# A change to a kernel

A Trainium2 kernel in Tile for eight cores. Each change is traced through the code before it is run; then its result is given, and at the end why.

## The inputs

From the reference program:

~~~python
kernel_name = 'mk_prb_d1_jaxref_r4_476f96'
~~~

The reference program's inputs, by name, type and shape, before any split over the cores:

~~~text
L0_attn_u: bfloat16 [1, 2048, 512]
L0_attn_in_proj_w: bfloat16 [2320, 512]
L0_attn_conv_w: bfloat16 [1280, 4]
L0_attn_conv_b: bfloat16 [1280]
L0_attn_dt_bias: bfloat16 [16]
L0_attn_A_log: bfloat16 [16]
L0_attn_D_skip: bfloat16 [16]
L0_attn_norm_w: bfloat16 [1024]
L0_attn_out_proj_w: bfloat16 [512, 1024]
L0_ffn_w_gate_router: bfloat16 [8, 512]
L0_ffn_w_gate_proj: bfloat16 [8, 192, 512]
L0_ffn_w_up_proj: bfloat16 [8, 192, 512]
L0_ffn_w_down_proj: bfloat16 [8, 512, 192]
~~~

## The kernel

This version passes the check below. Lines that stand in the diff are not repeated here, as marked.

~~~python
# ... lines 1 to 4 stand in the diff
from concourse.libnrt import (
    PhysicalAddress,
    get_dma_mask_from_physical,
    logical_to_physical_core_id,
)
bf16 = mybir.dt.bfloat16
f32 = mybir.dt.float32
u32 = mybir.dt.uint32
ET = mybir.EngineType
AF = mybir.ActivationFunctionType
OP = mybir.AluOpType
GROUPS = [list(range(8))]
PSUM = bass.MemoryType.PSUM
def input_shard_spec():
    return {}
def phys_of(arm, r):
    lg = arm.logical - arm.logical % 8 + r
# ... lines 22 to 109 stand in the diff
        WDB = sb.tile([128, 8, 512], bf16, name="WDB")
        SP.dma_start_transpose(out=WDB[:].rearrange("p e d -> p (e d)")[:, None, :], in_=wd_f[:, 64:192])
        WO = sb.tile([128, 8, 512], bf16, name="WO")
# ... lines 113 to 136 stand in the diff
        xc = sb.tile([128, 4, 259], bf16, name="xc")
        sq = sb.tile([128, 4, 259], bf16, name="sq")
        for k in range(4):
            V.tensor_tensor(out=xc[:, k, :], in0=xT[:, k, 13:272], in1=mean_ps[:, 0:259], op=OP.subtract)
            S.activation(out=sq[:, k, :], in_=xc[:, k, :], func=AF.Square)
        var_ps = ps.tile([128, 512], f32, tag="mm", name="var_ps")
        for k in range(4):
            T.matmul(var_ps[:, 0:259], lhsT=o512, rhs=sq[:, k, :], start=k == 0, stop=k == 3)
        rstd = sb.tile([128, 259], f32, name="rstd")
        S.activation(out=rstd[:], in_=var_ps[:, 0:259], func=AF.Ln, bias=epsc[:, 0:1])
        S.activation(out=rstd[:], in_=rstd[:], func=AF.Exp, scale=-0.5)
        V.tensor_scalar(out=rstd[:, 0:3], in0=rstd[:, 0:3], scalar1=flag[:, 0:1], scalar2=None, op0=OP.mult)
        xn = sb.tile([128, 4, 259], bf16, name="xn")
        for k in range(4):
# ... lines 151 to 212 stand in the diff
        for tt in range(2):
            T.transpose(btp[:, tt * 128 : tt * 128 + 128], BC[:, 0, tt * 128 : tt * 128 + 128], ident)
        V.tensor_copy(out=Btok[:].rearrange("p t n -> p (t n)"), in_=btp[:])
        cbp = pst.tile([128, 512], f32, tag="t", name="cbp")
# ... lines 217 to 350 stand in the diff
            cc.wait_inc(cc.sems[0], inc, acquire=[rcv[:]])
# ... lines 352 to 417 stand in the diff
~~~

## The check

Each version is built for the chip and then run in the instruction-level simulator with its race detector on. The run must end, and the outputs must be finite and agree with the reference within bounds. A version can fail by a data race, a semaphore race, a deadlock, NaN or inf, wrong values, a read of memory that it has not written, or a refusal by the build. The simulator fills memory that was never written with NaN and refuses most reads of bytes that still belong to an earlier tile. Tile gives a tile its slot at its first write; tiles of one tag take their slots in the order in which the code first writes them, while other ready work may be reordered; a deadlock over slots is found when the kernel is built.

## Change 1, to the kernel above

~~~diff
--- before.py
+++ after.py
@@ -1,4 +1,3 @@
-from contextlib import ExitStack
 import ml_dtypes
 import numpy as np
 from concourse import bass, mybir
@@ -22,88 +21,75 @@
     return logical_to_physical_core_id(lg, arm.node_id_4, trn_type="TRN2")
 def consts():
     i = np.arange(128)
-    cb = np.zeros((128, 4, 128), np.float32)
-    cb[:, 0] = np.eye(128)
-    cb[:, 1] = 1.0 / 512
-    cb[:, 2] = i[:, None] <= i[None, :]
-    cb[:, 3] = i[:, None] > i[None, :]
-    cf = np.zeros((128, 2 * 128 + 8), np.float32)
-    cf[:, 0:128] = i[:, None] <= i[None, :]
-    cf[:, 128:256] = 1.0
-    cf[:, 256:264] = np.arange(8)
-    sel = np.zeros((8, 12, 128), np.float32)
-    for j in range(12):
-        for p in range(128):
-            sel[(128 * j + p) // 192, j, p] = 1.0
+    cb = np.zeros((128, 648), np.float32)
+    cb[:, 0:128] = np.eye(128)
+    cb[:, 128:256] = 1.0 / 512
+    cb[:, 256:384] = i[:, None] <= i[None, :]
+    cb[:, 384:512] = 1.0
+    cb[:, 640:648] = np.arange(8)
     flag = np.ones((8, 128), np.float32)
     flag[0] = 0.0
-    b = ml_dtypes.bfloat16
-    return cb.astype(b), cf, sel.astype(b), flag
+    return cb.astype(ml_dtypes.bfloat16), flag
 def kernel(tc, ins, outs):
     nc = tc.nc
     V, S, G, T, SP = nc.vector, nc.scalar, nc.gpsimd, nc.tensor, nc.sync
     x = ins["L0_attn_u"][0]
     win = ins["L0_attn_in_proj_w"]
     out = outs[0][0]
-    cbn, cfn, seln, flagn = consts()
+    cbn, flagn = consts()
     cb_d = nc.inline_tensor(cbn, name="cb_d")
-    cf_d = nc.inline_tensor(cfn, name="cf_d")
-    sel_d = nc.inline_tensor(seln, name="sel_d")
     flag_d = nc.inline_tensor(flagn, name="flag_d")
     with (
         tc.sbuf_pool(name="sb", bufs=1) as sb,
         tc.sbuf_pool(name="wk", bufs=3) as wk,
-        ExitStack() as early_stack,
-        ExitStack() as late_stack,
+        tc.tile_pool(name="dram", bufs=1, space=bass.MemoryType.DRAM) as dr,
         tc.tile_pool(name="ps", bufs=4, space=PSUM) as ps,
         tc.tile_pool(name="pst", bufs=2, space=PSUM) as pst,
         tc.tile_pool(name="acc", bufs=2, space=PSUM) as accp,
+        tc.manual_schedule(engines={ET.Activation}),
     ):
-        ea = early_stack.enter_context(tc.sbuf_pool(name="ea", bufs=1))
+        S.preload_act_table_set("natural_log_exp_and_others")
         pid = SP.partition_id()
+        cb = sb.tile([128, 648], bf16, name="cb")
+        S.dma_start(out=cb[:], in_=cb_d[:])
+        ident, o512, tri, ones = (cb[:, i * 128 : i * 128 + 128] for i in range(4))
+        iota8 = cb[:, 640:648]
+        cw = sb.tile([128, 10, 4], bf16, name="cw")
+        S.dma_start(out=cw[:], in_=ins["L0_attn_conv_w"].rearrange("(m p) k -> p m k", p=128))
         xT = sb.tile([128, 4, 272], bf16, name="xT")
         SP.dma_start_transpose(out=xT[:, :, 16:272], in_=x[bass.ds(pid * 256, 256), :])
         SP.dma_start_transpose(out=xT[:, :, 0:16], in_=x[bass.ds(((pid + 7) % 8) * 256 + 240, 16), :])
         flag = sb.tile([128, 1], f32, name="flag")
         SP.dma_start(out=flag[:], in_=flag_d[bass.ds(pid, 1), :].rearrange("a p -> p a"))
-        cb = sb.tile([128, 4, 128], bf16, name="cb")
-        S.dma_start(out=cb[:], in_=cb_d[:])
-        ident, o512, tri, upp = cb[:, 0, :], cb[:, 1, :], cb[:, 2, :], cb[:, 3, :]
-        cf = sb.tile([128, 264], f32, name="cf")
-        S.dma_start(out=cf[:], in_=cf_d[:])
-        triF, onesF, iota8 = cf[:, 0:128], cf[:, 128:256], cf[:, 256:264]
-        cw = sb.tile([128, 10, 4], bf16, name="cw")
-        S.dma_start(out=cw[:], in_=ins["L0_attn_conv_w"].rearrange("(m p) k -> p m k", p=128))
         bcl = sb.tile([128, 3, 16], bf16, name="bcl")
-        for i, n in enumerate(["L0_attn_dt_bias", "L0_attn_A_log", "L0_attn_D_skip"]):
+        for i, n in enumerate(["L0_attn_dt_bias", "L0_attn_A_log"]):
             G.dma_start(out=bcl[:, i, :], in_=ins[n][None, :].to_broadcast([128, 16]))
-        cbias = sb.tile([128, 2], bf16, name="cbias")
-        with nc.allow_non_contiguous_dma(reason="small"):
-            G.dma_start(out=cbias[:], in_=ins["L0_attn_conv_b"][1024:1280].rearrange("(m p) -> p m", p=128))
-        cbrow = sb.tile([1, 1024], bf16, name="cbrow")
-        G.dma_start(out=cbrow[:], in_=ins["L0_attn_conv_b"][None, 0:1024])
+        wr = sb.tile([8, 512], bf16, name="wr")
+        G.dma_start(out=wr[:], in_=ins["L0_ffn_w_gate_router"][:])
+        cbias = sb.tile([128, 10], bf16, name="cbias")
+        Dcol = sb.tile([128, 8], bf16, name="Dcol")
         nw = sb.tile([128, 8], bf16, name="nw")
         with nc.allow_non_contiguous_dma(reason="small"):
+            G.dma_start(out=cbias[:], in_=ins["L0_attn_conv_b"].rearrange("(m p) -> p m", p=128))
+            for i in range(2):
+                G.dma_start(out=Dcol[64 * i : 64 * i + 64, :],
+                            in_=ins["L0_attn_D_skip"].rearrange("(m t) -> t m", t=2)[i : i + 1, :].to_broadcast([64, 8]))
             G.dma_start(out=nw[:], in_=ins["L0_attn_norm_w"].rearrange("(m p) -> p m", p=128))
-        wr = sb.tile([8, 512], bf16, name="wr")
-        G.dma_start(out=wr[:], in_=ins["L0_ffn_w_gate_router"][:])
-        sel = sb.tile([8, 12, 128], bf16, name="sel")
-        G.dma_start(out=sel[:], in_=sel_d[:])
-        xres = sb.tile([128, 2, 512], bf16, name="xres")
-        def wT(name, src, r0, r1, sb=sb):
+        def wT(name, src, r0, r1):
             t = sb.tile([128, 4, r1 - r0], bf16, name=name)
             SP.dma_start_transpose(out=t[:], in_=src[r0:r1, :])
             return t
         W1 = wT("W1", win, 2048, 2320)
-        WX = [wT(f"WX{i}", win, 1024 + 512 * i, 1536 + 512 * i, ea) for i in range(2)]
-        WZ = [wT(f"WZ{i}", win, 512 * i, 512 * i + 512, ea) for i in range(2)]
-        SP.dma_start(out=xres[:], in_=x[bass.ds(pid * 256, 256), :].rearrange("(t p) d -> p t d", p=128))
+        WX = [wT(f"WX{i}", win, 1024 + 512 * i, 1536 + 512 * i) for i in range(2)]
+        WZ = wT("WZ", win, 0, 1024)
+        xres = sb.tile([128, 2, 512], bf16, name="xres")
         wg_f = ins["L0_ffn_w_gate_proj"].rearrange("e f d -> (e f) d")
         wu_f = ins["L0_ffn_w_up_proj"].rearrange("e f d -> (e f) d")
         WG, WU = [], []
-        for i in range(4):
-            WG.append(wT(f"WG{i}", wg_f, 384 * i, 384 * i + 384))
-            WU.append(wT(f"WU{i}", wu_f, 384 * i, 384 * i + 384))
+        for i in range(2):
+            WG.append(wT(f"WG{i}", wg_f, 768 * i, 768 * i + 768))
+            WU.append(wT(f"WU{i}", wu_f, 768 * i, 768 * i + 768))
+        SP.dma_start(out=xres[:], in_=x[bass.ds(pid * 256, 256), :].rearrange("(t p) d -> p t d", p=128))
         wd_f = ins["L0_ffn_w_down_proj"].rearrange("e d f -> (e d) f")
         WDA = sb.tile([128, 8, 512], bf16, name="WDA")
         SP.dma_start_transpose(out=WDA[:].rearrange("p e d -> p (e d)")[:, None, :], in_=wd_f[:, 0:128])
@@ -113,24 +99,20 @@
         SP.dma_start_transpose(out=WO[:], in_=ins["L0_attn_out_proj_w"][:])
         cwf = sb.tile([128, 10, 4], f32, name="cwf")
         V.tensor_copy(out=cwf[:], in_=cw[:])
-        bcf = sb.tile([128, 3, 16], f32, name="bcf")
-        V.tensor_copy(out=bcf[:], in_=bcl[:])
-        onesb = sb.tile([1, 128], bf16, name="onesb")
-        V.memset(onesb[:], 1.0)
-        dg = ea.tile([128, 10, 4, 128], bf16, name="dg")
-        for m in [8, 9]:
-            for k in range(4):
-                V.tensor_scalar(out=dg[:, m, k, :], in0=ident, scalar1=cwf[:, m, k : k + 1], scalar2=None, op0=OP.mult)
-        for m in range(8):
-            for k in range(4):
-                G.tensor_scalar(out=dg[:, m, k, :], in0=ident, scalar1=cwf[:, m, k : k + 1], scalar2=1.0, op0=OP.mult, op1=OP.mult)
-        DI = ea.tile([128, 16, 128], bf16, name="DI")
-        for h in range(16):
-            G.tensor_scalar(out=DI[:, h, :], in0=ident, scalar1=bcf[:, 2, h : h + 1], scalar2=1.0, op0=OP.mult, op1=OP.mult)
         epsc = sb.tile([128, 1], f32, name="epsc")
         V.memset(epsc[:], 1e-5)
         mhalf = sb.tile([128, 1], f32, name="mhalf")
         V.memset(mhalf[:], -0.5)
+        dg = sb.tile([128, 10, 4, 128], bf16, name="dg")
+        def mkdg(m, eng):
+            for k in range(4):
+                c = cwf[:, m, k : k + 1]
+                if eng is S:
+                    S.activation(out=dg[:, m, k, :], in_=ident, func=AF.Copy, scale=c)
+                else:
+                    eng.tensor_scalar(out=dg[:, m, k, :], in0=ident, scalar1=c, scalar2=1.0, op0=OP.mult, op1=OP.mult)
+        for m, e in ((8, V), (9, S), (0, V), (1, S)):
+            mkdg(m, e)
         mean_ps = ps.tile([128, 512], f32, tag="mm", name="mean_ps")
         for k in range(4):
             T.matmul(mean_ps[:, 0:259], lhsT=o512, rhs=xT[:, k, 13:272], start=k == 0, stop=k == 3)
@@ -151,62 +133,133 @@
             V.tensor_tensor(out=xn[:, k, :], in0=xc[:, k, :], in1=rstd[:], op=OP.mult)
         def tok(tt, k):
             return xn[:, k, 3 + tt * 128 : 131 + tt * 128]
+        bcf = sb.tile([128, 2, 16], f32, name="bcf")
+        V.tensor_copy(out=bcf[:], in_=bcl[:, 0:2, :])
+        eA = sb.tile([128, 16], f32, name="eA")
+        S.activation(out=eA[:], in_=bcf[:, 1, :], func=AF.Exp)
         dps = pst.tile([128, 512], f32, tag="t", name="dps")
         for tt in range(2):
             for k in range(4):
                 T.matmul(dps[:, tt * 16 : tt * 16 + 16], lhsT=tok(tt, k), rhs=W1[:, k, 256:272], start=k == 0, stop=k == 3)
-        dv = sb.tile([128, 6, 2, 16], f32, name="dv")
-        u_, a_, dt_, dA, cs_, w2 = (dv[:, i] for i in range(6))
-        V.tensor_tensor(out=u_, in0=dps[:, 0:32].rearrange("p (t h) -> p t h", t=2), in1=bcf[:, 0:1, :].to_broadcast([128, 2, 16]), op=OP.add)
-        V.tensor_scalar(out=a_, in0=u_, scalar1=-1.0, scalar2=None, op0=OP.mult)
-        V.tensor_tensor(out=a_, in0=u_, in1=a_, op=OP.max)
+        dv = sb.tile([128, 10, 32], f32, name="dv")
+        u_, a_, dt_, dl_, cs_, bs_, w2_, w2p, r2, dec_ = (dv[:, i, :] for i in range(10))
+        def th(a):
+            return a.rearrange("p (t h) -> p t h", t=2)
+        V.tensor_tensor(out=th(u_), in0=th(dps[:, 0:32]), in1=bcf[:, 0:1, :].to_broadcast([128, 2, 16]), op=OP.add)
+        V.scalar_tensor_tensor(out=a_, in0=u_, scalar=-1.0, in1=u_, op0=OP.mult, op1=OP.max)
         S.activation(out=a_, in_=a_, func=AF.Exp, scale=-1.0)
         S.activation(out=a_, in_=a_, func=AF.Ln, bias=1.0)
         V.scalar_tensor_tensor(out=dt_, in0=u_, scalar=0.0, in1=a_, op0=OP.max, op1=OP.add)
-        eA = sb.tile([128, 16], f32, name="eA")
-        S.activation(out=eA[:], in_=bcf[:, 1, :], func=AF.Exp)
-        for tt in range(2):
-            V.scalar_tensor_tensor(out=dA[:, tt, :], in0=dt_[:, tt, :], scalar=-1.0, in1=eA[:], op0=OP.mult, op1=OP.mult)
+        dAb = sb.tile([128, 32], bf16, name="dAb")
+        V.scalar_tensor_tensor(out=th(dAb[:]), in0=th(dt_), scalar=-1.0, in1=eA[:].unsqueeze(1).to_broadcast([128, 2, 16]), op0=OP.mult, op1=OP.mult)
+        V.tensor_scalar(out=dl_, in0=dt_, scalar1=1e-30, scalar2=None, op0=OP.max)
+        S.activation(out=dl_, in_=dl_, func=AF.Ln)
         cps = pst.tile([128, 512], f32, tag="t", name="cps")
-        dA2 = dA.rearrange("p t h -> p (t h)")
-        T.matmul(cps[:, 0:32], lhsT=triF, rhs=dA2, start=True, stop=True)
-        T.matmul(cps[:, 32:64], lhsT=onesF, rhs=dA2, start=True, stop=True)
-        cs2 = cs_.rearrange("p t h -> p (t h)")
-        V.tensor_copy(out=cs2, in_=cps[:, 0:32])
-        ex = sb.tile([128, 4, 2, 16], f32, name="ex")
-        e_, dec_, Dt = ex[:, 0], ex[:, 1], ex[:, 2]
-        S.activation(out=e_.rearrange("p t h -> p (t h)"), in_=cps[:, 0:32], func=AF.Exp)
-        S.activation(out=Dt.rearrange("p t h -> p (t h)"), in_=cps[:, 32:64], func=AF.Exp)
-        V.tensor_tensor(out=cs2, in0=cps[:, 32:64], in1=cs2, op=OP.subtract)
-        S.activation(out=dec_.rearrange("p t h -> p (t h)"), in_=cs2, func=AF.Exp)
-        V.tensor_tensor(out=w2, in0=dt_, in1=dec_, op=OP.mult)
-        E = [ea.tile([128, 16, 128], bf16, name=f"E{i}") for i in range(2)]
-        for tt in range(2):
-            for q in range(4):
-                sps = ps.tile([128, 512], f32, tag="mm", name="sps")
-                for i in range(4):
-                    h = 4 * q + i
-                    dU = wk.tile([128, 128], bf16, name="dU", bufs=6)
-                    V.tensor_scalar(out=dU[:], in0=upp, scalar1=dA[:, tt, h : h + 1], scalar2=None, op0=OP.mult)
-                    T.matmul(sps[:, i * 128 : i * 128 + 128], lhsT=dU[:], rhs=tri, start=True, stop=True)
-                S.activation(out=E[tt][:, 4 * q : 4 * q + 4, :].rearrange("p h l -> p (h l)"), in_=sps[:], func=AF.Exp)
-        raw = ea.tile([128, 10, 259], bf16, name="raw")
+        T.matmul(cps[:, 0:32], lhsT=tri, rhs=dAb[:], start=True, stop=True)
+        T.matmul(cps[:, 32:64], lhsT=ones, rhs=dAb[:], start=True, stop=True)
+        V.tensor_tensor(out=bs_, in0=dl_, in1=cps[:, 0:32], op=OP.subtract)
+        V.tensor_copy(out=cs_, in_=cps[:, 0:32])
+        V.tensor_tensor(out=r2, in0=cps[:, 32:64], in1=cs_, op=OP.subtract)
+        eb = sb.tile([128, 32], bf16, name="eb")
+        S.activation(out=eb[:], in_=cps[:, 0:32], func=AF.Exp)
+        Dt = sb.tile([128, 2, 16], f32, name="Dt")
+        S.activation(out=Dt[:].rearrange("p t h -> p (t h)"), in_=cps[:, 32:64], func=AF.Exp)
+        S.activation(out=dec_, in_=r2, func=AF.Exp)
+        V.tensor_tensor(out=w2_, in0=dt_, in1=dec_, op=OP.mult)
+        V.tensor_tensor(out=w2p[:, 0:16], in0=w2_[:, 0:16], in1=Dt[:, 1, :], op=OP.mult)
+        V.tensor_copy(out=w2p[:, 16:32], in_=w2_[:, 16:32])
+        etp = pst.tile([16, 256], bf16, tag="t", name="etp")
+        for tt in range(2):
+            T.transpose(etp[:, tt * 128 : tt * 128 + 128], eb[:, tt * 16 : tt * 16 + 16], ident)
+        eT = sb.tile([16, 256], bf16, name="eT")
+        V.tensor_copy(out=eT[:], in_=etp[:])
+        e_d = dr.tile([16, 256], bf16, name="e_d")
+        G.dma_start(out=e_d[:], in_=eT[:])
+        Ce = sb.tile([128, 16, 256], bf16, name="Ce")
+        G.dma_start(out=Ce[:], in_=e_d[:].unsqueeze(0).to_broadcast([128, 16, 256]))
+        WrT = sb.tile([128, 4, 9], bf16, name="WrT")
+        wrp = pst.tile([128, 4, 8], bf16, tag="t", name="wrp")
+        for k in range(4):
+            T.transpose(wrp[:, k, :], wr[:, k * 128 : k * 128 + 128], ident[0:8, 0:8])
+        V.tensor_copy(out=WrT[:, :, 0:8], in_=wrp[:])
+        V.memset(WrT[:, :, 8:9], 1.0 / 512)
+        rps = pst.tile([128, 512], f32, tag="t", name="rps")
+        for k in range(4):
+            T.matmul(rps[:, 0:8], lhsT=o512, rhs=WrT[:, k, 0:8], start=k == 0, stop=k == 3)
+        for tt in range(2):
+            c0 = 8 + tt * 10
+            for k in range(4):
+                T.matmul(rps[:, c0 : c0 + 9], lhsT=xT[:, k, 16 + tt * 128 : 144 + tt * 128], rhs=WrT[:, k, :], start=k == 0, stop=k == 3)
+            for k in range(4):
+                T.matmul(rps[:, c0 + 9 : c0 + 10], lhsT=sq[:, k, 3 + tt * 128 : 131 + tt * 128], rhs=o512[:, 0:1], start=k == 0, stop=k == 3)
+        rs = sb.tile([128, 64], f32, name="rs")
+        V.tensor_copy(out=rs[:, 0:28], in_=rps[:, 0:28])
+        rr = rs[:, 8:28].rearrange("p (t c) -> p t c", t=2)
+        rt = sb.tile([128, 2, 64], f32, name="rt")
+        ix = sb.tile([128, 2, 8], u32, name="ix")
+        S.activation(out=rt[:, :, 41:42], in_=rr[:, :, 9:10], func=AF.Ln, bias=epsc[:, 0:1])
+        S.activation(out=rt[:, :, 41:42], in_=rt[:, :, 41:42], func=AF.Exp, scale=-0.5)
+        V.tensor_scalar(out=rt[:, :, 40:41], in0=rr[:, :, 8:9], scalar1=-512.0, scalar2=None, op0=OP.mult)
+        for tt in range(2):
+            V.scalar_tensor_tensor(out=rt[:, tt, 0:8], in0=rs[:, 0:8], scalar=rt[:, tt, 40:41], in1=rr[:, tt, 0:8], op0=OP.mult, op1=OP.add)
+            V.max(out=rt[:, tt, 8:16], in_=rt[:, tt, 0:8])
+            V.max_index(out=ix[:, tt, :], in_max=rt[:, tt, 8:16], in_values=rt[:, tt, 0:8])
+        V.tensor_copy(out=rt[:, :, 16:18], in_=ix[:, :, 0:2])
+        V.tensor_tensor(out=rt[:, :, 42:43], in0=rt[:, :, 9:10], in1=rt[:, :, 8:9], op=OP.subtract)
+        V.tensor_tensor(out=rt[:, :, 42:43], in0=rt[:, :, 42:43], in1=rt[:, :, 41:42], op=OP.mult)
+        S.activation(out=rt[:, :, 43:44], in_=rt[:, :, 42:43], func=AF.Exp)
+        V.tensor_scalar(out=rt[:, :, 44:45], in0=rt[:, :, 43:44], scalar1=1.0, scalar2=None, op0=OP.add)
+        V.reciprocal(out=rt[:, :, 44:45], in_=rt[:, :, 44:45])
+        V.tensor_tensor(out=rt[:, :, 45:46], in0=rt[:, :, 43:44], in1=rt[:, :, 44:45], op=OP.mult)
+        for q in range(2):
+            o = rt[:, :, 24 + 8 * q : 32 + 8 * q]
+            V.tensor_tensor(out=o, in0=iota8.unsqueeze(1).to_broadcast([128, 2, 8]), in1=rt[:, :, 16 + q : 17 + q].to_broadcast([128, 2, 8]), op=OP.is_equal)
+            V.tensor_tensor(out=o, in0=o, in1=rt[:, :, 44 + q : 45 + q].to_broadcast([128, 2, 8]), op=OP.mult)
+        wbf = sb.tile([128, 2, 8], bf16, name="wbf")
+        V.tensor_tensor(out=wbf[:], in0=rt[:, :, 24:32], in1=rt[:, :, 32:40], op=OP.add)
+        wtp = pst.tile([8, 256], bf16, tag="t", name="wtp")
+        for tt in range(2):
+            T.transpose(wtp[:, tt * 128 : tt * 128 + 128], wbf[:, tt, :], ident)
+        wTt = sb.tile([8, 256], bf16, name="wTt")
+        V.tensor_copy(out=wTt[:], in_=wtp[:])
+        w_d = dr.tile([8, 256], bf16, name="w_d")
+        G.dma_start(out=w_d[:], in_=wTt[:])
+        wbc = sb.tile([128, 8, 256], bf16, name="wbc")
+        G.dma_start(out=wbc[:], in_=w_d[:].unsqueeze(0).to_broadcast([128, 8, 256]))
+        E = [sb.tile([128, 16, 128], bf16, name=f"E{i}") for i in range(2)]
+        def decay(tt, q):
+            sps = ps.tile([128, 512], f32, tag="mm", name="sps")
+            for i in range(4):
+                h = tt * 16 + 4 * q + i
+                T.matmul(sps[:, i * 128 : i * 128 + 128], lhsT=dAb[:, h : h + 1].to_broadcast([128, 128]), rhs=tri, start=True, stop=True)
+            for i in range(4):
+                h = tt * 16 + 4 * q + i
+                S.activation(out=E[tt][:, 4 * q + i, :], in_=sps[:, i * 128 : i * 128 + 128], func=AF.Exp, bias=bs_[:, h : h + 1])
+        raw = sb.tile([128, 10, 259], bf16, name="raw")
         def inproj(m):
             w, c = (W1, (m - 8) * 128) if m >= 8 else (WX[m // 4], (m % 4) * 128)
-            p = ps.tile([128, 512], f32, tag="mm", name="ipp")
+            p = accp.tile([128, 512], f32, tag="acc", name="ipp")
             for k in range(4):
                 T.matmul(p[:, 0:259], lhsT=w[:, k, c : c + 128], rhs=xn[:, k, :], start=k == 0, stop=k == 3)
-            if m % 2:
-                S.activation(out=raw[:, m, :], in_=p[:, 0:259], func=AF.Copy)
-            else:
-                V.tensor_copy(out=raw[:, m, :], in_=p[:, 0:259])
+            V.tensor_copy(out=raw[:, m, :], in_=p[:, 0:259])
+        for m, e in ((2, G), (3, G), (4, V), (5, V), (6, G), (7, V)):
+            mkdg(m, e)
+        order = (8, 9, 0, 1, 2, 3, 4, 5, 6, 7)
+        for i, m in enumerate(order):
+            inproj(m)
+            if i < 8:
+                decay(i // 4, i % 4)
+        S.preload_act_table_set("silu_and_others")
+        cbf = sb.tile([128, 10], f32, name="cbf")
+        V.tensor_copy(out=cbf[:], in_=cbias[:])
+        def conv(m, o):
+            p = ps.tile([128, 512], f32, tag="mm", name="cvp")
+            for k in range(4):
+                T.matmul(p[:, 0:256], lhsT=dg[:, m, k, :], rhs=raw[:, m, k : k + 256], start=k == 0, stop=k == 3)
+            S.activation(out=o, in_=p[:, 0:256], func=AF.Silu, bias=cbf[:, m : m + 1])
         BC = sb.tile([128, 2, 256], bf16, name="BC")
         for m in (8, 9):
-            inproj(m)
-            p = ps.tile([128, 512], f32, tag="mm", name="cvp")
-            for k in range(4):
-                T.matmul(p[:, 0:256], lhsT=dg[:, m, k, :], rhs=raw[:, m, k : k + 256], start=k == 0, stop=k == 3)
-            S.activation(out=BC[:, m - 8, :], in_=p[:, 0:256], func=AF.Silu, bias=cbias[:, m - 8 : m - 7])
+            conv(m, BC[:, m - 8, :])
         Btok = sb.tile([128, 2, 128], bf16, name="Btok")
         CBm = sb.tile([128, 2, 128], bf16, name="CBm")
         btp = pst.tile([128, 256], bf16, tag="t", name="btp")
@@ -217,134 +270,36 @@
         for tt in range(2):
             c = slice(tt * 128, tt * 128 + 128)
             T.matmul(cbp[:, c], lhsT=BC[:, 0, c], rhs=BC[:, 1, c], start=True, stop=True)
-        V.tensor_tensor(out=CBm[:], in0=cbp[:, 0:256].rearrange("p (t l) -> p t l", t=2), in1=cb[:, 2:3, :].to_broadcast([128, 2, 128]), op=OP.mult)
-        for tt in range(2):
-            V.tensor_tensor(out=E[tt][:], in0=E[tt][:], in1=CBm[:, tt : tt + 1, :].to_broadcast([128, 16, 128]), op=OP.mult)
+        V.tensor_tensor(out=CBm[:], in0=cbp[:, 0:256].rearrange("p (t l) -> p t l", t=2), in1=tri.unsqueeze(1).to_broadcast([128, 2, 128]), op=OP.mult)
+        xsT = sb.tile([128, 8, 256], bf16, name="xsT")
         for m in range(8):
-            inproj(m)
-        xs = ea.tile([128, 2, 1024], bf16, name="xs")
+            conv(m, xsT[:, m, :])
+        xs = sb.tile([128, 2, 1024], bf16, name="xs")
+        xde = sb.tile([128, 3, 1024], bf16, name="xde")
+        def hb8(ap):
+            return ap.unsqueeze(2).to_broadcast([128, 8, 64])
+        def h8(ap):
+            return ap.rearrange("p (h q) -> p h q", h=8)
         for half in range(2):
+            hsl = slice(half * 512, half * 512 + 512)
             for tt in range(2):
-                p = ps.tile([128, 512], f32, tag="mm", name="cvx")
-                for mm in range(4):
-                    m = half * 4 + mm
-                    T.matmul(p[:, mm * 128 : mm * 128 + 128], lhsT=onesb[:], rhs=cbrow[:, m * 128 : m * 128 + 128], start=True, stop=False)
-                    for k in range(4):
-                        T.matmul(p[:, mm * 128 : mm * 128 + 128], lhsT=raw[:, m, tt * 128 + k : tt * 128 + k + 128], rhs=dg[:, m, k, :], start=False, stop=k == 3)
-                S.activation(out=xs[:, tt, half * 512 : half * 512 + 512], in_=p[:], func=AF.Silu)
-        zs = sb.tile([128, 2, 1024], bf16, name="zs")
+                tp = pst.tile([128, 512], bf16, tag="t", name="xtp")
+                for i in range(4):
+                    T.transpose(tp[:, i * 128 : i * 128 + 128], xsT[:, half * 4 + i, tt * 128 : tt * 128 + 128], ident)
+                w = slice(tt * 16 + half * 8, tt * 16 + half * 8 + 8)
+                V.tensor_tensor(out=h8(xde[:, tt, hsl]), in0=h8(tp[:]), in1=hb8(w2p[:, w]), op=OP.mult)
+                S.activation(out=xs[:, tt, hsl], in_=tp[:], func=AF.Copy)
+        send = sb.tile([128, 8, 132], bf16, name="send")
         for half in range(2):
+            hsl = slice(half * 512, half * 512 + 512)
+            p = ps.tile([128, 512], f32, tag="mm", name="sp_")
             for tt in range(2):
-                p = ps.tile([128, 512], f32, tag="mm", name="zp")
-                for k in range(4):
-                    T.matmul(p[:], lhsT=tok(tt, k), rhs=WZ[half][:, k, :], start=k == 0, stop=k == 3)
-                S.activation(out=zs[:, tt, half * 512 : half * 512 + 512], in_=p[:], func=AF.Silu)
-        send = sb.tile([128, 8, 132], bf16, name="send")
-        yl = sb.tile([128, 2, 1024], f32, name="yl")
-        st0 = sb.tile([128, 1024], f32, name="st0")
-        st1 = ea.tile([128, 1024], f32, name="st1")
-        def hb(ap2):
-            return ap2.unsqueeze(2).to_broadcast([128, 16, 64])
-        for tt in range(2):
-            xdt = wk.tile([128, 16, 64], bf16, name="xdt", bufs=2)
-            xv = xs[:, tt, :].rearrange("p (h q) -> p h q", h=16)
-            V.tensor_tensor(out=xdt[:], in0=xv, in1=hb(dt_[:, tt, :]), op=OP.mult)
-            xde = wk.tile([128, 16, 64], bf16, name="xde", bufs=2)
-            G.tensor_tensor(out=xde[:], in0=xv, in1=hb(w2[:, tt, :]), op=OP.mult)
-            for half in range(2):
-                p = ps.tile([128, 512], f32, tag="mm", name="yp")
-                for i in range(8):
-                    h = half * 8 + i
-                    T.matmul(p[:, i * 64 : i * 64 + 64], lhsT=E[tt][:, h, :], rhs=xdt[:, h, :], start=True, stop=False)
-                    T.matmul(p[:, i * 64 : i * 64 + 64], lhsT=DI[:, h, :], rhs=xv[:, h, :], start=False, stop=True)
-                S.activation(out=yl[:, tt, half * 512 : half * 512 + 512], in_=p[:], func=AF.Copy)
-            for half in range(2):
-                p = ps.tile([128, 512], f32, tag="mm", name="sp_")
-                T.matmul(p[:], lhsT=Btok[:, tt, :], rhs=xde[:].rearrange("p h q -> p (h q)")[:, half * 512 : half * 512 + 512], start=True, stop=True)
-                hsl = slice(half * 512, half * 512 + 512)
-                if tt == 0:
-                    V.tensor_copy(out=st0[:, hsl], in_=p[:])
-                    V.tensor_tensor(out=st1[:, hsl].rearrange("p (h q) -> p h q", h=8), in0=st0[:, hsl].rearrange("p (h q) -> p h q", h=8),
-                                    in1=Dt[:, 1, half * 8 : half * 8 + 8].unsqueeze(2).to_broadcast([128, 8, 64]), op=OP.mult)
-                else:
-                    V.tensor_tensor(out=send[:, half * 4 : half * 4 + 4, 0:128], in0=st1[:, hsl].rearrange("p (s f) -> p s f", s=4),
-                                    in1=p[:].rearrange("p (s f) -> p s f", s=4), op=OP.add)
+                T.matmul(p[:], lhsT=Btok[:, tt, :], rhs=xde[:, tt, hsl], start=tt == 0, stop=tt == 1)
+            S.activation(out=send[:, half * 4 : half * 4 + 4, 0:128], in_=p[:].rearrange("p (s f) -> p s f", s=4), func=AF.Copy)
         Dal = sb.tile([128, 8, 2], f32, name="Dal")
         V.tensor_tensor(out=Dal[:], in0=Dt[:, 0, :].rearrange("p (s f) -> p s f", s=8), in1=Dt[:, 1, :].rearrange("p (s f) -> p s f", s=8), op=OP.mult)
         V.tensor_copy(out=send[:, :, 128:130], in_=Dal[:])
         V.tensor_tensor(out=send[:, :, 130:132], in0=Dal[:], in1=send[:, :, 128:130], op=OP.subtract)
-        WrT = sb.tile([128, 4, 9], bf16, name="WrT")
-        wrp = pst.tile([128, 4, 8], bf16, tag="t", name="wrp")
-        for k in range(4):
-            T.transpose(wrp[:, k, :], wr[:, k * 128 : k * 128 + 128], ident[0:8, 0:8])
-        V.tensor_copy(out=WrT[:, :, 0:8], in_=wrp[:])
-        V.memset(WrT[:, :, 8:9], 1.0 / 512)
-        rps = pst.tile([128, 512], f32, tag="t", name="rps")
-        for k in range(4):
-            T.matmul(rps[:, 0:8], lhsT=o512, rhs=WrT[:, k, 0:8], start=k == 0, stop=k == 3)
-        for tt in range(2):
-            c0 = 8 + tt * 10
-            for k in range(4):
-                T.matmul(rps[:, c0 : c0 + 9], lhsT=xT[:, k, 16 + tt * 128 : 144 + tt * 128], rhs=WrT[:, k, :], start=k == 0, stop=k == 3)
-            for k in range(4):
-                T.matmul(rps[:, c0 + 9 : c0 + 10], lhsT=sq[:, k, 3 + tt * 128 : 131 + tt * 128], rhs=o512[:, 0:1], start=k == 0, stop=k == 3)
-        rs = sb.tile([128, 64], f32, name="rs")
-        V.tensor_copy(out=rs[:, 0:28], in_=rps[:, 0:28])
-        wTt = sb.tile([8, 256], bf16, name="wTt")
-        wtp = pst.tile([8, 256], bf16, tag="t", name="wtp")
-        for tt in range(2):
-            c0 = 8 + tt * 10
-            rt = wk.tile([128, 64], f32, name="rt", bufs=2)
-            ix = wk.tile([128, 8], u32, name="ix", bufs=2)
-            sc, m8, ixf, wa, wb = rt[:, 0:8], rt[:, 8:16], rt[:, 16:24], rt[:, 24:32], rt[:, 32:40]
-            V.tensor_scalar(out=rt[:, 40:41], in0=rs[:, c0 + 8 : c0 + 9], scalar1=-512.0, scalar2=None, op0=OP.mult)
-            V.scalar_tensor_tensor(out=sc, in0=rs[:, 0:8], scalar=rt[:, 40:41], in1=rs[:, c0 : c0 + 8], op0=OP.mult, op1=OP.add)
-            V.tensor_scalar(out=rt[:, 46:47], in0=rs[:, c0 + 9 : c0 + 10], scalar1=1e-5, scalar2=None, op0=OP.add)
-            G.tensor_tensor(out=rt[:, 41:42], in0=rt[:, 46:47], in1=mhalf[:], op=OP.pow)
-            V.max(out=m8, in_=sc)
-            V.max_index(out=ix[:], in_max=m8, in_values=sc)
-            V.tensor_copy(out=ixf, in_=ix[:])
-            V.scalar_tensor_tensor(out=rt[:, 42:43], in0=m8[:, 0:1], scalar=m8[:, 1:2], in1=rt[:, 41:42], op0=OP.subtract, op1=OP.mult)
-            S.activation(out=rt[:, 43:44], in_=rt[:, 42:43], func=AF.Tanh, scale=0.5)
-            V.tensor_scalar(out=rt[:, 44:45], in0=rt[:, 43:44], scalar1=0.5, scalar2=0.5, op0=OP.mult, op1=OP.add)
-            V.tensor_scalar(out=rt[:, 45:46], in0=rt[:, 43:44], scalar1=-0.5, scalar2=0.5, op0=OP.mult, op1=OP.add)
-            V.tensor_scalar(out=wa, in0=iota8, scalar1=ixf[:, 0:1], scalar2=rt[:, 44:45], op0=OP.is_equal, op1=OP.mult)
-            V.tensor_scalar(out=wb, in0=iota8, scalar1=ixf[:, 1:2], scalar2=rt[:, 45:46], op0=OP.is_equal, op1=OP.mult)
-            wbf = wk.tile([128, 8], bf16, name="wbf", bufs=2)
-            V.tensor_tensor(out=wbf[:], in0=wa, in1=wb, op=OP.add)
-            T.transpose(wtp[:, tt * 128 : tt * 128 + 128], wbf[:], ident)
-        V.tensor_copy(out=wTt[:], in_=wtp[:])
-        hT = sb.tile([128, 12, 256], bf16, name="hT")
-        for j in range(12):
-            i, c = j // 3, (j % 3) * 128
-            p = ps.tile([128, 512], f32, tag="mm", name="gup")
-            for k in range(4):
-                T.matmul(p[:, 0:256], lhsT=WG[i][:, k, c : c + 128], rhs=xn[:, k, 3:259], start=k == 0, stop=k == 3)
-            for k in range(4):
-                T.matmul(p[:, 256:512], lhsT=WU[i][:, k, c : c + 128], rhs=xn[:, k, 3:259], start=k == 0, stop=k == 3)
-            wp = pst.tile([128, 512], f32, tag="t", name="wp")
-            T.matmul(wp[:, 0:256], lhsT=sel[:, j, :], rhs=wTt[:], start=True, stop=True)
-            sg = wk.tile([128, 256], bf16, name="sg")
-            S.activation(out=sg[:], in_=p[:, 0:256], func=AF.Silu)
-            sw = wk.tile([128, 256], bf16, name="sw")
-            V.tensor_tensor(out=sw[:], in0=sg[:], in1=wp[:, 0:256], op=OP.mult)
-            V.tensor_tensor(out=hT[:, j, :], in0=sw[:], in1=p[:, 256:512], op=OP.mult)
-        WDM = sb.tile([128, 4, 512], bf16, name="WDM")
-        for i in range(4):
-            V.tensor_copy(out=WDM[0:64, i, :], in_=WDB[64:128, 2 * i, :])
-            S.activation(out=WDM[64:128, i, :], in_=WDA[0:64, 2 * i + 1, :], func=AF.Copy)
-        mx = sb.tile([128, 2, 512], f32, name="mx")
-        for tt in range(2):
-            p = accp.tile([128, 512], f32, tag="acc", name="dn")
-            for j in range(12):
-                i = j // 3
-                w = (WDA[:, 2 * i, :], WDM[:, i, :], WDB[:, 2 * i + 1, :])[j % 3]
-                T.matmul(p[:], lhsT=hT[:, j, tt * 128 : tt * 128 + 128], rhs=w, start=j == 0, stop=j == 11)
-            V.tensor_tensor(out=mx[:, tt, :], in0=p[:], in1=xres[:, tt, :], op=OP.add)
-        nwf = sb.tile([128, 8], f32, name="nwf")
-        V.tensor_copy(out=nwf[:], in_=nw[:])
-        for m in range(8):
-            G.tensor_scalar(out=WO[:, m, :], in0=WO[:, m, :], scalar1=nwf[:, m : m + 1], scalar2=1.0, op0=OP.mult, op1=OP.mult)
         rcv = sb.tile([128, 8, 132], bf16, name="rcv")
         with tc.collective(replica_groups=GROUPS, shared_outs=[rcv[:]], sems=1) as cc:
             inc = cc.remote_dma_broadcast_einops(rcv[:], send[:], remote_sem=cc.sems[0], rearrange="R P S F -> S P R F")
@@ -352,66 +307,122 @@
         pre = sb.tile([128, 8, 128], f32, name="pre")
         preb = sb.tile([128, 8, 128], bf16, name="preb")
         V.memset(preb[:, 0, :], 0.0)
-        V.tensor_copy(out=pre[:, 1, :], in_=rcv[:, 0, 0:128])
         Df = sb.tile([128, 8, 2], f32, name="Df")
-        V.tensor_tensor(out=Df[:], in0=rcv[:, :, 128:130], in1=rcv[:, :, 130:132], op=OP.add)
-        for r in range(2, 8):
-            for j in range(2):
-                c = slice(j * 64, j * 64 + 64)
-                V.scalar_tensor_tensor(out=pre[:, r, c], in0=pre[:, r - 1, c], scalar=Df[:, r - 1, j : j + 1], in1=rcv[:, r - 1, c], op0=OP.mult, op1=OP.add)
-        S.activation(out=preb[:, 1:8, :], in_=pre[:, 1:8, :], func=AF.Copy)
+        with tc.high_priority():
+            V.tensor_tensor(out=Df[:], in0=rcv[:, :, 128:130], in1=rcv[:, :, 130:132], op=OP.add)
+            V.tensor_copy(out=pre[:, 1, :], in_=rcv[:, 0, 0:128])
+            for r in range(2, 8):
+                for j in range(2):
+                    c = slice(j * 64, j * 64 + 64)
+                    V.scalar_tensor_tensor(out=pre[:, r, c], in0=pre[:, r - 1, c], scalar=Df[:, r - 1, j : j + 1], in1=rcv[:, r - 1, c], op0=OP.mult, op1=OP.add)
+            V.tensor_copy(out=preb[:, 1:8, :], in_=pre[:, 1:8, :])
         prv0 = sb.tile([128, 8, 128], bf16, name="prv0")
         with tc.collective(replica_groups=GROUPS, shared_outs=[prv0[:]], sems=1) as cc:
             inc = cc.remote_dma_broadcast_einops(prv0[:], preb[:], remote_sem=cc.sems[0], rearrange="R P S F -> S P R F")
             cc.wait_inc(cc.sems[0], inc, acquire=[prv0[:]])
+        zs = sb.tile([128, 8, 256], bf16, name="zs")
+        for mm in range(4):
+            p = ps.tile([128, 512], f32, tag="mm", name="zp")
+            for j in range(2):
+                m = mm * 2 + j
+                for k in range(4):
+                    T.matmul(p[:, j * 256 : j * 256 + 256], lhsT=WZ[:, k, m * 128 : m * 128 + 128], rhs=xn[:, k, 3:259], start=k == 0, stop=k == 3)
+            S.activation(out=zs[:, 2 * mm : 2 * mm + 2, :].rearrange("p m l -> p (m l)"), in_=p[:], func=AF.Silu)
+        Dcf = sb.tile([128, 8], f32, name="Dcf")
+        V.tensor_copy(out=Dcf[:], in_=Dcol[:])
+        xDz = sb.tile([128, 8, 256], bf16, name="xDz")
+        for m in range(8):
+            G.tensor_scalar(out=xDz[:, m, :], in0=xsT[:, m, :], scalar1=Dcf[:, m : m + 1], scalar2=1.0, op0=OP.mult, op1=OP.mult)
+            G.tensor_tensor(out=xDz[:, m, :], in0=xDz[:, m, :], in1=zs[:, m, :], op=OP.mult)
+        st0 = sb.tile([128, 1024], f32, name="st0")
+        V.tensor_tensor(out=xde[:, 2, :].rearrange("p (h q) -> p h q", h=16), in0=xs[:, 0, :].rearrange("p (h q) -> p h q", h=16),
+                        in1=w2_[:, 0:16].unsqueeze(2).to_broadcast([128, 16, 64]), op=OP.mult)
+        for half in range(2):
+            hsl = slice(half * 512, half * 512 + 512)
+            p = ps.tile([128, 512], f32, tag="mm", name="sp0")
+            T.matmul(p[:], lhsT=Btok[:, 0, :], rhs=xde[:, 2, hsl], start=True, stop=True)
+            S.activation(out=st0[:, hsl], in_=p[:], func=AF.Copy)
+        for tt in range(2):
+            V.scalar_tensor_tensor(out=E[tt][:], in0=E[tt][:], scalar=1e30, in1=CBm[:, tt : tt + 1, :].to_broadcast([128, 16, 128]), op0=OP.min, op1=OP.mult)
+        hT = sb.tile([128, 12, 256], bf16, name="hT")
+        for j in range(12):
+            i, c = j // 6, (j % 6) * 128
+            p = ps.tile([128, 512], f32, tag="mm", name="gup")
+            for k in range(4):
+                T.matmul(p[:, 0:256], lhsT=WG[i][:, k, c : c + 128], rhs=xn[:, k, 3:259], start=k == 0, stop=k == 3)
+            for k in range(4):
+                T.matmul(p[:, 256:512], lhsT=WU[i][:, k, c : c + 128], rhs=xn[:, k, 3:259], start=k == 0, stop=k == 3)
+            sg = wk.tile([128, 256], bf16, name="sg")
+            S.activation(out=sg[:], in_=p[:, 0:256], func=AF.Silu)
+            sw = wk.tile([128, 256], bf16, name="sw")
+            e0 = 2 * (j // 3)
+            if j % 3 == 1:
+                for q in range(2):
+                    c = slice(64 * q, 64 * q + 64)
+                    V.tensor_tensor(out=sw[c], in0=sg[c], in1=wbc[c, e0 + q, :], op=OP.mult)
+            else:
+                V.tensor_tensor(out=sw[:], in0=sg[:], in1=wbc[:, e0 + j % 3 // 2, :], op=OP.mult)
+            V.tensor_tensor(out=hT[:, j, :], in0=sw[:], in1=p[:, 256:512], op=OP.mult)
+        WDM = sb.tile([128, 4, 512], bf16, name="WDM")
+        for i in range(4):
+            V.tensor_copy(out=WDM[0:64, i, :], in_=WDB[64:128, 2 * i, :])
+            V.tensor_copy(out=WDM[64:128, i, :], in_=WDA[0:64, 2 * i + 1, :])
+        nwf = sb.tile([128, 8], f32, name="nwf")
+        V.tensor_copy(out=nwf[:], in_=nw[:])
+        for m in range(8):
+            G.tensor_scalar(out=WO[:, m, :], in0=WO[:, m, :], scalar1=nwf[:, m : m + 1], scalar2=1.0, op0=OP.mult, op1=OP.mult)
+        V.tensor_tensor(out=Ce[:], in0=Ce[:], in1=BC[:, 1:2, :].to_broadcast([128, 16, 256]), op=OP.mult)
+        prv1 = sb.tile([128, 1024], bf16, name="prv1")
         p0 = prv0[:].rearrange("p s f -> p (s f)")
-        prv1 = sb.tile([128, 1024], bf16, name="prv1")
-        tmp = wk.tile([128, 16, 64], f32, name="tmp", bufs=1)
-        V.tensor_tensor(out=tmp[:], in0=p0.rearrange("p (h q) -> p h q", h=16), in1=hb(Dt[:, 0, :]), op=OP.mult)
-        V.tensor_tensor(out=prv1[:], in0=tmp[:].rearrange("p h q -> p (h q)"), in1=st0[:], op=OP.add)
-        early_stack.close()
-        la = late_stack.enter_context(tc.sbuf_pool(name="la", bufs=2, reuse_waits="tile"))
+        tmp = pre[:].rearrange("p r f -> p (r f)")
+        V.tensor_tensor(out=tmp.rearrange("p (h q) -> p h q", h=16), in0=p0.rearrange("p (h q) -> p h q", h=16),
+                        in1=Dt[:, 0, :].unsqueeze(2).to_broadcast([128, 16, 64]), op=OP.mult)
+        V.tensor_tensor(out=prv1[:], in0=tmp, in1=st0[:], op=OP.add)
+        mx = sb.tile([128, 2, 512], f32, name="mx")
         fo = sb.tile([128, 2, 512], bf16, name="fo")
-        for tt in range(2):
+        g = sb.tile([128, 2, 8, 512], bf16, name="g")
+        out_v = out.rearrange("(r t p) d -> t p r d", p=128, t=2)
+        for tt in range(2):
+            ts_ = slice(tt * 128, tt * 128 + 128)
+            p = accp.tile([128, 512], f32, tag="acc", name="dn")
+            for j in range(12):
+                i = j // 3
+                w = (WDA[:, 2 * i, :], WDM[:, i, :], WDB[:, 2 * i + 1, :])[j % 3]
+                T.matmul(p[:], lhsT=hT[:, j, ts_], rhs=w, start=j == 0, stop=j == 11)
+            V.tensor_tensor(out=mx[:, tt, :], in0=p[:], in1=xres[:, tt, :], op=OP.add)
             pv = p0 if tt == 0 else prv1[:]
-            y = la.tile([128, 1024], f32, name="y", bufs=2)
-            yb = la.tile([128, 1024], bf16, name="yb", bufs=2)
+            yb = sb.tile([128, 8, 128], bf16, name=f"yb{tt}")
+            yq = xde[:, tt, :].rearrange("p (m l) -> p m l", m=8)
             for half in range(2):
-                hsl = slice(half * 512, half * 512 + 512)
-                p = ps.tile([128, 512], f32, tag="mm", name="yo")
-                T.matmul(p[:], lhsT=BC[:, 1, tt * 128 : tt * 128 + 128], rhs=pv[:, hsl], start=True, stop=True)
-                V.tensor_tensor(out=y[:, hsl].rearrange("p (h q) -> p h q", h=8), in0=p[:].rearrange("p (h q) -> p h q", h=8),
-                                in1=e_[:, tt, half * 8 : half * 8 + 8].unsqueeze(2).to_broadcast([128, 8, 64]), op=OP.mult)
-                V.tensor_tensor(out=y[:, hsl], in0=y[:, hsl], in1=yl[:, tt, hsl], op=OP.add)
-                V.tensor_tensor(out=yb[:, hsl], in0=y[:, hsl], in1=zs[:, tt, hsl], op=OP.mult)
-            ssq = wk.tile([128, 2], f32, name="ssq", bufs=2)
-            S.activation(out=y[:], in_=yb[:], func=AF.Square, accum_out=ssq[:, 0:1])
-            V.tensor_scalar(out=ssq[:, 1:2], in0=ssq[:, 0:1], scalar1=1.0 / 1024, scalar2=1e-5, op0=OP.mult, op1=OP.add)
-            G.tensor_tensor(out=ssq[:, 0:1], in0=ssq[:, 1:2], in1=mhalf[:], op=OP.pow)
-            yT = la.tile([128, 8, 128], bf16, name="yT", bufs=2)
-            for half in range(2):
-                tp = pst.tile([128, 512], bf16, tag="t", name="ytp")
-                for i in range(4):
-                    m = half * 4 + i
-                    T.transpose(tp[:, i * 128 : i * 128 + 128], yb[:, m * 128 : m * 128 + 128], ident)
-                if half:
-                    V.tensor_copy(out=yT[:, 4:8, :].rearrange("p m l -> p (m l)"), in_=tp[:])
-                else:
-                    S.activation(out=yT[:, 0:4, :].rearrange("p m l -> p (m l)"), in_=tp[:], func=AF.Copy)
+                msl = slice(half * 4, half * 4 + 4)
+                p = ps.tile([128, 512], f32, tag="mm", name="yp")
+                for h in range(half * 8, half * 8 + 8):
+                    o = p[64 * (h % 2) : 64 * (h % 2) + 64, (h // 2 % 4) * 128 : (h // 2 % 4) * 128 + 128]
+                    T.matmul(o, lhsT=xs[:, tt, h * 64 : h * 64 + 64], rhs=E[tt][:, h, :], start=True, stop=False)
+                    T.matmul(o, lhsT=pv[:, h * 64 : h * 64 + 64], rhs=Ce[:, h, ts_], start=False, stop=True)
+                V.tensor_tensor(out=yb[:, msl, :], in0=p[:].rearrange("p (m l) -> p m l", m=4), in1=zs[:, msl, ts_], op=OP.mult)
+                V.tensor_tensor(out=yb[:, msl, :], in0=yb[:, msl, :], in1=xDz[:, msl, ts_], op=OP.add)
+                S.activation(out=yq[:, msl, :], in_=yb[:, msl, :], func=AF.Square)
             p = accp.tile([128, 512], f32, tag="acc", name="op")
             for m in range(8):
-                T.matmul(p[:], lhsT=yT[:, m, :], rhs=WO[:, m, :], start=m == 0, stop=m == 7)
+                T.matmul(p[:], lhsT=yb[:, m, :], rhs=WO[:, m, :], start=m == 0, stop=m == 7)
+            ss = pst.tile([128, 512], f32, tag="t", name="ss")
+            for m in range(8):
+                T.matmul(ss[:, 0:1], lhsT=yq[:, m, :], rhs=ones[:, 0:1], start=m == 0, stop=m == 7)
+            ssq = wk.tile([128, 2], f32, name="ssq", bufs=2)
+            V.tensor_scalar(out=ssq[:, 1:2], in0=ss[:, 0:1], scalar1=1.0 / 1024, scalar2=1e-5, op0=OP.mult, op1=OP.add)
+            G.tensor_tensor(out=ssq[:, 0:1], in0=ssq[:, 1:2], in1=mhalf[:], op=OP.pow)
             V.scalar_tensor_tensor(out=fo[:, tt, :], in0=p[:], scalar=ssq[:, 0:1], in1=mx[:, tt, :], op0=OP.mult, op1=OP.add)
-        g = la.tile([128, 8, 2, 512], bf16, name="g", bufs=1)
-        with tc.collective(replica_groups=GROUPS, shared_outs=[g[:]], sems=1) as cc:
-            for arm in tc.SwitchCoreId([ET.Pool], n=512):
-                me = arm.logical % 8
-                src, dst = phys_of(arm, me), phys_of(arm, 0)
-                pa = PhysicalAddress.from_phys(dst)
-                cc.remote_dma_fused([bass.RemoteDMATransfer(
-                    dma_engine_mask=get_dma_mask_from_physical(src, dst), srcs=[fo[:].rearrange("p t d -> p (t d)")],
-                    dsts=[bass.Dst(g[:, me].rearrange("p t d -> p (t d)"), rid=pa.rid, pnc=pa.pnc, write_sem=cc.sems[0].sem)])])
-                if me == 0:
-                    cc.wait_inc(cc.sems[0], sum(get_dma_mask_from_physical(phys_of(arm, q), dst).bit_count() for q in range(8)), acquire=[g[:]])
-        with tc.If(pid == 0):
-            SP.dma_start(out=out.rearrange("(r t p) d -> p r t d", p=128, t=2), in_=g[:])
+            with tc.collective(replica_groups=GROUPS, shared_outs=[g[:, tt]], sems=1) as cc:
+                for arm in tc.SwitchCoreId([ET.Pool], n=512):
+                    me = arm.logical % 8
+                    src, dst = phys_of(arm, me), phys_of(arm, 0)
+                    pa = PhysicalAddress.from_phys(dst)
+                    cc.remote_dma_fused([bass.RemoteDMATransfer(
+                        dma_engine_mask=get_dma_mask_from_physical(src, dst), srcs=[fo[:, tt, :]],
+                        dsts=[bass.Dst(g[:, tt, me, :], rid=pa.rid, pnc=pa.pnc, write_sem=cc.sems[0].sem)])])
+                    if me == 0:
+                        cc.wait_inc(cc.sems[0], sum(get_dma_mask_from_physical(phys_of(arm, q), dst).bit_count() for q in range(8)), acquire=[g[:, tt]])
+        for tt in range(2):
+            with tc.If(pid == 0):
+                SP.dma_start(out=out_v[tt], in_=g[:, tt])
~~~

### Trace

1. Hunks in order.
   - Imports and constants: `ExitStack` goes. `consts` returns one bf16 `[128, 648]` array and `flag`; `cf`, `sel` and `upp` go.
   - Pools: `ea` and `la` vanish, their tiles move into `sb`, and a DRAM pool `dr` and `manual_schedule` for Activation appear.
   - Loads: `WZ`, `WG` and `WU` become wider; `cbias` covers 10 blocks; `Dcol` is new.
   - `mkdg` builds `dg` on three engines.
   - Delta section: `dAb` in bf16, `bs_`, `w2p`, and DRAM round trips `e_d`→`Ce` and `w_d`→`wbc`. The router moves earlier.
   - `decay` replaces the `dU` matmuls; `conv` and the PE transposes replace `cvx`.
   - State is accumulated in PSUM; `st0` and the gating move behind the collectives.
   - The final part computes a channel-major `yb` and uses two final collectives on `g[:, tt]`.

2. Does everything fit now that no early pool is closed? Bytes per partition:
   - Start to `W1`: 4728 + 2176 = 6904. `WX` 8192, `WZ` 8192, `xres` 2048 give 25336.
   - `WG`+`WU` 24576 and `WDA`+`WDB`+`WO` 24576 give 74488. `cwf` and two constants 168 and `dg` 10240 give 84896.
   - `xc`, `sq`, `rstd`, `xn` 7252 give 92148. Delta tiles 2240 give 94388.
   - `Ce` 8192, router 1448, `wbc` 4096, `E` 8192, `raw` 5180, and `cbf`/`BC`/`Btok`/`CBm` 2088 give 123584.
   - `xsT`, `xs`, `xde` 14336, then `send`, `Dal`, `rcv` 4288, give 142208.
   - `pre` 4096, `preb` 2048, `Df` 64, `prv0` 2048, `zs` 4096, `Dcf` 32, `xDz` 4096, `st0` 4096, `hT` 6144 give 168928.
   - `sg`+`sw` with three slots 3072, `WDM` 4096, `nwf` 32, `prv1` 2048, `mx` 4096, `fo` 2048, `g` 16384, two `yb` 4096, `ssq` 16 give 204816.
   - The Trainium skill's SBUF page gives about 208 KiB usable, or 212992. About 8176 bytes remain for padding of small tiles, which is far less. It fits. PSUM is 4 + 2 + 2 = 8 banks.

3. Is some constant read under an old layout? `ident, o512, tri, ones` are columns 0, 128, 256 and 384, matching `cb[:, 384:512] = 1.0`; `iota8` is 640:648. `bcl[:, 2]` is no longer written, and `V.tensor_copy(out=bcf[:], in_=bcl[:, 0:2, :])` reads only rows 0 and 1. The removed helper `hb` has no later use.

4. Delta values. `dAb` is -dt·exp(A_log); `cps[:, 0:32]` is its prefix sum and `cps[:, 32:64]` its total. `bs_` is ln(dt) minus the prefix. In `decay(0, 0)`, head 0, the stationary operand is `dAb[:, 0:1]` broadcast over 128 columns, so every output partition holds the prefix at column l. ACT adds `bs_[:, h : h + 1]` for partition s, giving dt_s·exp(cs_l - cs_s). Both prefixes come from the same rounded `dAb`, so they cancel consistently. At `decay(1, 3)`, i = 3, h = 31, the last column.

5. Above the diagonal (l < s) the exponent is positive and is no longer masked beforehand. Can inf reach the output? `V.scalar_tensor_tensor(... scalar=1e30 ... op0=OP.min, op1=OP.mult)` turns inf into 1e30 before the multiply by `CBm`, whose masked entries are zero through `tri`. So inf·0 does not arise. Whether the exponent really exceeds the fp32 range depends on inputs not printed; a transient inf in `E` stays a residual risk if the check looks at intermediates. `dl_` clamps dt at 1e-30, so the Ln cannot give -inf.

6. The DRAM round trips. `etp` takes two `[16, 128]` transposes, and `eT` is copied, written to `e_d`, then broadcast into `Ce`. These two DMAs from one engine, a write and then a read of `e_d`, are not ordered by the queue, but `e_d` is a DRAM-pool tile, so its write and read are tracked and get a semaphore. `w_d` is the same.

7. Router. `ix` is written for both `tt` before the joint copy. Column 42 is the second score minus the first, times rstd; 44 becomes 1/(1+e) and 45 e/(1+e). These equal the old tanh forms. In the FFN loop, j = 0 uses expert 0, j = 1 splits 0 and 1 at partition 64, j = 2 uses 1; j = 11 uses 6 + 1 = 7. The inner `c = slice(...)` overwrites `c` only after that trip's matmuls, and the head of the next trip resets it.

8. Convolution: raw columns k..k+255 with k up to 3 end at 258, inside 259. `xsT` block m then transposes into `xtp` of `[128, 512]` bf16. V and ACT both read that bank; a collision of two readers would be an error on the chip, but same-bank accesses by two engines within one tensor are serialised.

9. State. `w2p` for the first tile is `w2_` times `Dt[:, 1]`, so accumulating both tiles in `sp_` equals the old st0·Dt1 plus the second term. `st0` itself is rebuilt from `xde[:, 2]` with plain `w2_`. `tmp` aliases `pre`, whose last reader is the `preb` copy, and `yq` aliases `xde[:, tt]`, last read by `sp_`; both are views of tracked tiles, so the write waits on the read.

10. Does `yp` lose a partial sum? Head h writes partitions 64·(h % 2) and column block (h // 2) % 4. For h = 0 and 1 the outputs share columns but lie in quadrants 0-1 and 2-3. Each head's start and stop matmuls are adjacent, and bank tracking with in-order TensorE keeps them so. A later `start` clears bits over the bank but not data, and by then earlier groups are complete. K = 128 throughout, so there is one row tile.

11. Output maths: p is the intra part plus `pv` against C·e, multiplied by `zs`, plus `xDz` = D·x·z. `Dcol` partition half i, column m holds D[2m+i], which matches channel 128m + p. The sum of squares is `yq` against a column of ones, scaled 1/1024.

12. Deadlock: ACT runs in program order. The "mm" users run mean, var, sps, cvp, sp_, zp, sp0, gup, yp, each consumed before the fourth next allocation. The "acc" pair `dn`, `op` is drained within each `tt`. The high-priority V operations wait on `rcv`, whose producers do not depend on them. No cycle shows. Exp and Ln all precede the `silu_and_others` preload; only Silu, Copy and Square follow it.

13. Final collectives: each `tt` sends `fo[:, tt, :]`, `[128, 512]`, to `g[:, tt, me, :]`, and core 0 waits for the sum over eight senders on its own `cc.sems[0]`, acquiring `g[:, tt]`. `out_v[tt]` is `[128, 8, 512]`, matching `g[:, tt]`. Slices of the two trips are disjoint.

14. Operand legality: GpSimd never touches PSUM; each V instruction has at most one PSUM tensor. ACT Copy with a `[128, 1]` scale in `mkdg` fits the ACTIVATE form. Rounding `dAb` to bf16 costs about 0.2–0.4 % per step, which mostly averages out; the bounds are not printed.

15. No certain fault was found. The riskiest new access is the unmasked exponential in `E`, closed by the `OP.min` against 1e30 before masking; rounding and SBUF margin come next. The forecast is a pass.

Verdict before the run: it passes the check (chance of passing: 69 in 100).

### Result

The version produced NaN or inf.

~~~text
concourse.bass_interp.WorkerFailure: Worker process crashed during simulation: 1 (exit code 1), 2 (exit code 1), 3 (exit code 1), 4 (exit code 1), 5 (exit code 1), 6 (exit code 1), 7 (exit code 1), 8 (exit code 1)
Worker 1 raised bass_rust.NonfiniteError: dt.float32@sps_401_set+384:[[512, 128], [1, 128]]_acted has 1747 nonfinite elements, 10.662841796875%
(The other workers' errors are in this exception's `raised`, and on stderr.)
~~~

## Trying a fix

Step 5 named the risk but left it open. In the message, `sps`, `+384` and `[1, 128]` are the fourth 128-column block of a `decay` bank, i = 3; 1747 of its 128·128 = 16384 activated fp32 values, 10.66 %, are nonfinite. The change's `bias=bs_[:, h : h + 1]` makes each exponent ln(dt_s) + cs_l - cs_s. The prefix sums fall, so for l < s the difference is positive, and above about 88.7 `AF.Exp` gives inf. `OP.min` with 1e30 acts on `E` only later. The repair must bound the biased sum before Exp, leaving l >= s exact. There the sum is at most about ln(dt_s), far below 60. Clamping `sps` alone or `bs_` alone would not do: the former is never positive and the latter also enters kept entries.

~~~diff
--- before.py
+++ after.py
@@ -235,5 +235,6 @@
             for i in range(4):
                 h = tt * 16 + 4 * q + i
-                S.activation(out=E[tt][:, 4 * q + i, :], in_=sps[:, i * 128 : i * 128 + 128], func=AF.Exp, bias=bs_[:, h : h + 1])
+                V.tensor_scalar(out=sps[:, i * 128 : i * 128 + 128], in0=sps[:, i * 128 : i * 128 + 128], scalar1=bs_[:, h : h + 1], scalar2=60.0, op0=OP.add, op1=OP.min)
+            S.activation(out=E[tt][:, 4 * q : 4 * q + 4, :].rearrange("p h l -> p (h l)"), in_=sps[:], func=AF.Exp)
         raw = sb.tile([128, 10, 259], bf16, name="raw")
         def inproj(m):
~~~

Every exponent is now at most 60, so Exp stays near 1.1e26, finite in fp32 and bf16, and `CBm` still zeroes the masked entries. The 32 added Vector operations rewrite fp32 words of `sps` in place, with one PSUM input each and no new space; ACT then reads the full bank once. No other printed Exp has a large positive argument. What remains is a fault hidden behind this one: bf16 `dAb` rounding, or the two final collectives. Chance of passing: 72 in 100.

The patched version failed with a semaphore race.

~~~text
concourse.bass_interp.WorkerRaceCondition: Worker process crashed during simulation: 2 (exit code 1), 4 (exit code 1)
Worker 2 raised bass_rust.SemaphoreRace: Pool (I-993) waits for semaphore $255 monotonic_255 >= 48, which can be met by core 2 (I-984) (incremented it to 34), core 1 (I-984) (incremented it to 36), core 6 (I-984) (incremented it to 38), core 4 (I-984) (incremented it to 40), core 5 (I-984) (incremented it to 42), core 7 (I-984) (incremented it to 44), core 0 (I-984) (incremented it to 46), core 3 (I-984) (incremented it to 48) and also by core 1 (I-984) (incremented it to 36), core 6 (I-984) (incremented it to 38), core 4 (I-984) (incremented it to 40), core 5 (I-984) (incremented it to 42), c [cut]
(The other workers' errors are in this exception's `raised`, and on stderr.)
~~~

### A second try, on top of the first

The first fault is gone: the nonfinite exponent no longer shows, and a fault it hid does. On core 1, Pool I-993 waits for 48; eight cores' I-984 each add 2, from 32 to 48. That fits the readiness round of the third collective, the `tt` = 0 one on `g`, after `rcv` and `prv0`. The change adds a fourth. Likely a peer that passed its own third wait signals again; nothing orders that behind core 1's third wait or behind every increment it counts. Round three follows `prv0`, hence data from all cores; only core 0 receives between rounds three and four. This repair removes that unanswered round: one collective after the loop.

~~~diff
--- before.py
+++ after.py
@@ -382,5 +382,5 @@
         mx = sb.tile([128, 2, 512], f32, name="mx")
         fo = sb.tile([128, 2, 512], bf16, name="fo")
-        g = sb.tile([128, 2, 8, 512], bf16, name="g")
+        g = sb.tile([128, 8, 2, 512], bf16, name="g")
         out_v = out.rearrange("(r t p) d -> t p r d", p=128, t=2)
         for tt in range(2):
@@ -415,15 +415,15 @@
             G.tensor_tensor(out=ssq[:, 0:1], in0=ssq[:, 1:2], in1=mhalf[:], op=OP.pow)
             V.scalar_tensor_tensor(out=fo[:, tt, :], in0=p[:], scalar=ssq[:, 0:1], in1=mx[:, tt, :], op0=OP.mult, op1=OP.add)
-            with tc.collective(replica_groups=GROUPS, shared_outs=[g[:, tt]], sems=1) as cc:
-                for arm in tc.SwitchCoreId([ET.Pool], n=512):
-                    me = arm.logical % 8
-                    src, dst = phys_of(arm, me), phys_of(arm, 0)
-                    pa = PhysicalAddress.from_phys(dst)
-                    cc.remote_dma_fused([bass.RemoteDMATransfer(
-                        dma_engine_mask=get_dma_mask_from_physical(src, dst), srcs=[fo[:, tt, :]],
-                        dsts=[bass.Dst(g[:, tt, me, :], rid=pa.rid, pnc=pa.pnc, write_sem=cc.sems[0].sem)])])
-                    if me == 0:
-                        cc.wait_inc(cc.sems[0], sum(get_dma_mask_from_physical(phys_of(arm, q), dst).bit_count() for q in range(8)), acquire=[g[:, tt]])
+        with tc.collective(replica_groups=GROUPS, shared_outs=[g[:]], sems=1) as cc:
+            for arm in tc.SwitchCoreId([ET.Pool], n=512):
+                me = arm.logical % 8
+                src, dst = phys_of(arm, me), phys_of(arm, 0)
+                pa = PhysicalAddress.from_phys(dst)
+                cc.remote_dma_fused([bass.RemoteDMATransfer(
+                    dma_engine_mask=get_dma_mask_from_physical(src, dst), srcs=[fo[:].rearrange("p t d -> p (t d)")],
+                    dsts=[bass.Dst(g[:, me].rearrange("p t d -> p (t d)"), rid=pa.rid, pnc=pa.pnc, write_sem=cc.sems[0].sem)])])
+                if me == 0:
+                    cc.wait_inc(cc.sems[0], sum(get_dma_mask_from_physical(phys_of(arm, q), dst).bit_count() for q in range(8)), acquire=[g[:]])
         for tt in range(2):
             with tc.If(pid == 0):
-                SP.dma_start(out=out_v[tt], in_=g[:, tt])
+                SP.dma_start(out=out_v[tt], in_=g[:, :, tt, :])
~~~

Three readiness rounds remain, as in the passing version, and the last follows `prv0`. Core 0 still expects one transfer per sender, so the count stands; `g` keeps its 16384 bytes, and each `g[:, :, tt, :]` matches `out_v[tt]` with `[128, 8, 512]`. The outputs have not yet been compared, so rounding in `dAb` and elsewhere could still fail the bounds. Earlier issue of the readiness signal is the other risk. Chance of passing: 79 in 100.

The patched version passed the check.

The run confirms that both failures are gone and the outputs agree; it was not run on a chip. It does not prove the third-and-fourth-collective reading, and the order behind `prv0` is inferred from the code, not printed. The first patch removes the overflow itself, and the second removes the extra round of signals. Given up is the change's separate first send on `g[:, tt]` before the second `tt`. `OP.min` with 1e30 is now redundant, since Exp stays near 1.1e26.

## Why change 1 failed

The rule that decides the first case comes from the message: the checker tests an activation's result, not only outputs, so a clamp on VectorE after Exp comes too late. The starting kernel escaped because `upp` masked `dA` before the matmul, so masked exponents were 0 and the rest were sums of negatives.

On a chip, by the printed code, only the checker objects to the overflow (not run): inf would be clamped to 1e30 and multiplied by a `CBm` entry that `tri` made zero.

The second rule concerns a wait for at least a count. An increment from another core that it did not count is safe only when ordered after the wait or after all the increments that it counted. On the reading above, having one final collective protected the starting kernel: no later round of signals followed it. The end of the message is cut, so it does not show which later increment could stand in for a counted one.

The trace in hindsight. Step 5 reached the first fault and left it open. It let `OP.min` settle the outputs and wrote that "a transient inf in `E` stays a residual risk if the check looks at intermediates"; step 15 then called the access "closed by the `OP.min`". The printed check names "NaN or inf" as a failure beside its demand that the outputs be finite, and the added clamp itself showed that overflow was expected. Step 5 noted that the exponent "is no longer masked beforehand", but did not name the old `upp` factor, listed as removed in step 1, as what had bounded it.

Step 13 examined core 0's data wait and the disjoint slices of the two final collectives. It did not ask what orders one collective's readiness signals against the next when seven cores receive nothing in between. The first failure stopped the run before this could show.

Step 12 is also incomplete: `ipp` takes tag "acc" and is not in its lists. That bears on neither failure.

To carry over. When a change moves a causal mask from before an Exp to after it, check that the Exp argument on the masked entries stays in range, and bound it there if it can grow large. A clamp after the Exp does not satisfy a checker that tests each activation's result for inf. When a change splits one collective into two, check what orders the second round's signals to each core behind that core's first wait, or behind all the increments that this wait counts. By itself, a gather to one core gives the others neither order.
